# A change to a kernel

A Trainium2 kernel in raw Bass. Each change is traced through the code before it is run; then its result is given, and at the end why.

## The inputs

The reference program's inputs, by name, type and shape:

~~~text
x: float32 [32, 256, 256]
ctx_1024: float32 [32, 256, 256]
g_xattn: float32 [2]
g_ffn: float32 [2]
L0_xattn_Wq: float32 [256, 256]
L0_xattn_bq: float32 [256]
L0_xattn_Wk: float32 [256, 16]
L0_xattn_bk: float32 [16]
L0_xattn_Wv: float32 [256, 16]
L0_xattn_bv: float32 [16]
L0_xattn_Wo: float32 [256, 256]
L0_xattn_bo: float32 [256]
L0_ffn_norm1_w: float32 [256]
L0_ffn_w1: float32 [1024, 256]
L0_ffn_act_scale: float32 [1]
L0_ffn_act_bias: float32 [1]
L0_ffn_norm2_w: float32 [1024]
L0_ffn_w2: float32 [256, 1024]
L1_xattn_Wq: float32 [256, 256]
L1_xattn_Wkv: float32 [32, 256]
L1_xattn_Wc: float32 [256, 256]
L1_ffn_n1_w: float32 [256]
L1_ffn_n2_w: float32 [256]
L1_ffn_wq: float32 [256, 256]
L1_ffn_wk: float32 [256, 256]
L1_ffn_wv: float32 [256, 256]
L1_ffn_wo: float32 [256, 256]
L1_ffn_qn_w: float32 [16]
L1_ffn_kn_w: float32 [16]
L1_ffn_gate_w: float32 [4, 256]
L1_ffn_e0_up: float32 [512, 256]
L1_ffn_e0_down: float32 [256, 512]
L1_ffn_e1_w1: float32 [512, 256]
L1_ffn_e1_w2: float32 [512, 256]
L1_ffn_e1_down: float32 [256, 512]
L1_ffn_e2_l1: float32 [512, 256]
L1_ffn_e2_l2: float32 [512, 512]
L1_ffn_e2_l3: float32 [512, 512]
L1_ffn_e2_l4: float32 [256, 512]
L1_ffn_e3_down: float32 [256, 256]
L1_ffn_e3_up: float32 [512, 256]
L1_ffn_e3_out: float32 [256, 512]
~~~

## The kernel

This version passes the check below. Parts that the changes do not touch are left out, as marked.

~~~python
import concourse.bass as bass
from concourse import mybir
from contextlib import ExitStack
F32 = mybir.dt.float32
BF16 = mybir.dt.bfloat16
U32 = mybir.dt.uint32
ALU = mybir.AluOpType
ACT = mybir.ActivationFunctionType
AX = mybir.AxisListType
P = 128
B, S, D = 32, 256, 256
NT = B * S // P
H, DK = 16, 16
DC = D // P
HID1 = 1024
# ... lines 16 to 18 left out
LN_EPS, EPS_NORM, EPS_Q, EPS_RMS = 1e-5, 1e-8, 1e-5, 1.1920929e-07
RND = 12582912.0
NEG = -1e30
def sl(i, n):
    return bass.ds(i, n)
# ... lines 24 to 40 left out
class Kernel:
# ... lines 42 to 45 left out
    def build(self):
        nc = self.nc
        with ExitStack() as c:
            def sb(name, shape, dt=F32):
                return c.enter_context(nc.sbuf_tensor(name, shape, dt))
# ... lines 51 to 53 left out
            self.RRMS = sb("rrms", [P, NT])
# ... lines 55 to 61 left out
            self.PS = c.enter_context(nc.psum_tensor("psum", [P, 8, 512], F32))
# ... lines 63 to 66 left out
            with nc.sbuf_tensor("x_all", [P, NT, D], F32) as self.X:
# ... lines 68 to 73 left out
    def load_phase(self):
        nc, a = self.nc, self.a
        with ExitStack() as c:
            def sem(name):
                return c.enter_context(nc.semaphore("ld_" + name))
            x_in = [sem(f"x_in{n}") for n in range(4)]
            gates_in, ident, stats, gates = sem("gates_in"), sem("ident"), sem("stats"), sem("gates")
            marks = sem("marks")
            MARK = c.enter_context(nc.sbuf_tensor("select_column", [P, 1], F32))
            G = c.enter_context(nc.sbuf_tensor("gates_raw", [P, 4], F32))
# ... lines 84 to 122 left out
    def norm_params(self, eps, rms_eps, raw=False):
        nc = self.nc
        step, sq_in, sq_out = self.np_step, self.np_var, self.np_root
        roots_before, n_roots = self.np_roots, 1 if rms_eps is None else 2
        self.np_roots += n_roots
        V, T, R, U = (self.NORM[:, k] for k in range(4))
        st, v = self.ST, nc.vector
        def on_vector(dve):
# ... lines 131 to 142 left out
            mean, rstd, rrms = self.MEAN[:], self.RSTD[:], self.RRMS[:]
# ... lines 144 to 167 left out
    def mqa(self, kind):
# ... lines 169 to 172 left out
        with ExitStack() as c:
            def sb(name, shape, dt=F32):
                return c.enter_context(nc.sbuf_tensor(f"{L}_{name}", shape, dt))
            def sem(name):
                return c.enter_context(nc.semaphore(f"{L}_{name}"))
# ... lines 178 to 219 left out
            w_in, consts = sem("weights_in"), sem("consts")
# ... lines 221 to 224 left out
            ke_ready, qt_ready, vp_ready = sem("k_by_parity"), sem("q_by_parity"), sem("v_ones")
# ... lines 226 to 228 left out
            nm_step, rec_ready, stats = sem("neg_max_step"), sem("rec_ready"), sem("stats")
# ... lines 230 to 236 left out
            ITEMS = [x for x in ORDER if x[0] in "vTOPpN"]
            FIRST, LAST = 2, B - 4
            def there(i, x):
                if not isinstance(i, int):
                    return True
                if x == "NM1-":
                    return 0 <= i < B
                if x[-1] == "-":
                    return 1 <= i <= B
                if x[0] == "x":
                    return -1 <= i < B
                if x[0] == "t" or x in ("v0", "T0"):
                    return 0 <= i < B
                if x[0] == "s" or x in ("NM0", "NM1"):
                    return -1 <= i < B - 1
                if x == "N":
                    return -3 <= i < B - 3
                return -2 <= i < B - 2
# ... lines 255 to 263 left out
            NB = len(ITEMS)
# ... lines 265 to 283 left out
            def known(b, least):
                return not (isinstance(b, int) and b < least)
# ... lines 286 to 320 left out
                def step(s):
                    if there(s[0], "p0"):
                        ctx(at(s, 2))
                steps(sp.Fori, prologue, step, lambda s: None)
            @block.gpsimd
            def _(pool):
# ... lines 327 to 388 left out
                def bias(s):
                    b, _, _ = s
                    pool.wait_ge(xn_ready, b + 1)
                    xs = self.X[:, sl(2 * b, 2), :]
# ... lines 393 to 401 left out
                def step(s):
                    i = s[0]
                    if there(i, "s0"):
                        queries(at(s, 1))
                        ones(at(s, 1))
                    if there(i, "p0"):
                        split(at(s, 2))
                        keys(at(s, 2))
                        if not gathered:
                            bias(at(s, 2))
# ... lines 412 to 487 left out
                def step(s):
                    for x in PAIR_ACT[kind].split():
                        item(x, s)
# ... lines 491 to 495 left out
            def _(dve):
# ... lines 497 to 577 left out
                def post(s):
                    b = s[0] - 1
                    xs = self.X[:, sl(2 * b, 2), :]
# ... lines 581 to 617 left out
                def step(s):
                    for x in PAIR_DVE[kind].split():
                        item(x, s)
# ... lines 621 to 626 left out
            def _(pe):
                mm, tr = nc.tensor.matmul, nc.tensor.transpose
# ... lines 629 to 786 left out
                def step(s):
                    for x in ORDER:
                        item(x, s)
# ... lines 790 to 793 left out
    def mha(self):
        nc, a = self.nc, self.a
        norm_on_vector, norm_on_scalar = self.norm_params(LN_EPS, EPS_RMS)
        with ExitStack() as c:
            def sb(name, shape, dt=F32):
                return c.enter_context(nc.sbuf_tensor(f"d_{name}", shape, dt))
            def sem(name):
                return c.enter_context(nc.semaphore(f"d_{name}"))
# ... lines 802 to 807 left out
            SQ = sb("qk_sq", [P, 2, 2 * D])
# ... lines 809 to 830 left out
            YB = sb("y", [P, 2, D])
# ... lines 832 to 839 left out
            w_in, w_scaled, consts = sem("weights_in"), sem("w_scaled"), sem("consts")
# ... lines 841 to 843 left out
            sq_step, ms_ready, ln_ready, rt_ready = sem("sq_step"), sem("ms_ready"), sem("ln_ready"), sem("rt_ready")
            newton, qk_normed = sem("newton"), sem("qk_normed")
            split_step, ke_ready, qt_ready, vp_ready = sem("high_low"), sem("k_by_parity"), sem("q_by_parity"), sem("v_ones")
            sc_ready, sc_used = sem("scores_ready"), sem("scores_used")
            st_ready, exp_done = sem("scores_t_ready"), sem("exp_done")
            nm_step, rec_ready, stats = sem("neg_max_step"), sem("rec_ready"), sem("stats")
            xr_ready, x1_out = sem("xr_ready"), sem("x1_out")
            y_ready, y_out = sem("y_ready"), sem("y_out")
            ORDER = MHA_PE.split()
            ITEMS = [x for x in ORDER if x[0] in "vTOPpN"]
            FIRST, LAST = 2, B - 4
            EARLY = ("p0", "p1", "p2")
            def there(i, x):
                if not isinstance(i, int):
                    return True
                if x == "NM1-":
                    return 0 <= i < B
                if x[-1] == "-":
                    return 1 <= i <= B
                if x[0] == "t" or x == "v0":
                    return 0 <= i < B
                if x[0] == "x":
                    return -1 <= i < B
                if x[0] == "s" or x in ("NM0", "NM1"):
                    return -1 <= i < B - 1
                if x == "N":
                    return -4 <= i < B - 4
                if x in EARLY:
                    return -3 <= i < B - 3
                return -2 <= i < B - 2
# ... lines 874 to 883 left out
            NB = len(ITEMS)
# ... lines 885 to 903 left out
            def known(b, least):
                return not (isinstance(b, int) and b < least)
# ... lines 906 to 935 left out
                def step(s):
                    i = s[0]
                    if there(i, "PR-"):
                        store(s)
# ... lines 940 to 1008 left out
                def step(s):
                    i = s[0]
                    queries(s, 1)
                    if there(i, "s0"):
                        keys(at(s, 1), 1)
                        ones(at(s, 1))
                        queries(at(s, 1), 0)
                    if there(i, "p5"):
                        split(at(s, 2))
                        keys(at(s, 2), 0)
# ... lines 1019 to 1094 left out
                def step(s):
                    for x in MHA_ACT.split():
                        item(x, s)
# ... lines 1098 to 1102 left out
            def _(dve):
# ... lines 1104 to 1186 left out
                def post(s):
                    b = s[0] - 1
                    xs = self.X[:, sl(2 * b, 2), :]
                    dve.wait_ge(xr_ready, 2 * b + 2)
                    f = filled(dve, s, "PR-")
                    v.tensor_tensor(XR[:, :, M0:D], XR[:, :, M0:D], w_bank[f][:, 0:2 * MW].rearrange("p (t d) -> p t d", t=2), ALU.add).then_inc(free[f], 1)
# ... lines 1193 to 1195 left out
                    v.scalar_tensor_tensor(YB[:], XR[:], self.TG[:, 3:4], xs, ALU.mult, ALU.add).then_inc(y_ready, 1)
                    for t in range(2):
                        v.bn_stats(self.ST[:, sl(2 * b + t, 1), :].rearrange("p o s -> p (o s)"), XR[:, t, :]).then_inc(stats, 1)
# ... lines 1199 to 1226 left out
                def step(s):
                    for x in MHA_DVE.split():
                        item(x, s)
                def tail(s):
                    for x in ("T0-", "T1-", "PX-", "PR-"):
                        item(x, s)
                    dve.wait_ge(stats, 2 * B)
                steps(dve.Fori, prologue, step, tail)
            @block.tensor
            def _(pe):
                mm, tr = nc.tensor.matmul, nc.tensor.transpose
# ... lines 1238 to 1297 left out
                def scores_t(s, u):
                    b, j, n = s
                    m, c, r = u // 8, u // 4 % 2, u % 4
                    if u % 8 == 0:
                        pe.wait_ge(qt_ready, 6 * b + 3 * m + 3)
# ... lines 1303 to 1321 left out
                def both(s, slots):
                    runs = []
                    for u in slots:
                        if there(s[0], f"t{u}"):
                            runs.append(scores_t(s, u))
                        if there(s[0], f"s{u}"):
# ... lines 1328 to 1331 left out
                def values(s, x):
# ... lines 1333 to 1337 left out
                    for k in range(2):
                        first = k * P
                        for e in range(2):
                            for r in range(4):
                                g = 4 * half + r
                                cols = slice(512 + e * P, 512 + (e + 1) * P) if k else slice(e * S, (e + 1) * S)
                                i = mm(w_bank[f][32 * r:32 * r + 32, e * S + first:(e + 1) * S], VP[:, n, k, 2 * g + e, :], EX[:, g, cols],
                                       start=k == 0 and e == 0, stop=True, skip_group_check=True)
                    i.then_inc(full[f], 1)
                def item(x, s):
                    if not there(s[0], x):
# ... lines 1349 to 1355 left out
                    elif x in ("T0-", "T1-"):
# ... lines 1357 to 1362 left out
                        for u in range(4):
                            t_ = tr(w_bank[f][:, u * P:(u + 1) * P], OV[:, k, u * P:(u + 1) * P], self.IDF[:])
# ... lines 1365 to 1370 left out
                    elif x == "PR-":
                        evicted((s, "OT-"), s, x)
                        f = use(s, x)
                        for t in range(2):
                            for cc in range(DC):
                                t_ = mm(w_bank[f][:, t * MW:(t + 1) * MW], OT[:, cc, t * P:(t + 1) * P], Wo[:, cc], start=cc == 0, stop=cc == DC - 1)
                        t_.then_inc(full[f], 1)
                    elif x in ("NM0", "NM1-"):
# ... lines 1379 to 1381 left out
                        for u in range(4):
                            t_ = tr(w_bank_b[f][:, u * P:(u + 1) * P], NMS[:, m, u, :], self.IDB[:])
# ... lines 1384 to 1392 left out
                    item("NM0", started(-1))
                def step(s):
                    for x in ORDER:
                        item(x, s)
                def tail(s):
                    for x in ORDER:
                        if x[-1] == "-" and x != "NM1-":
                            item(x, s)
                steps(pe.Fori, prologue, step, tail)
    def bit_ffn(self):
# ... lines 1403 to 1408 stand in the diff
            def sem(name):
                return c.enter_context(nc.semaphore(f"b_{name}"))
            WF = sb("w_float", [P, 2, KH1 * HID1])
            W1 = sb("w1", [P, KH1, HID1], BF16)
            W2 = sb("w2", [P, KH2, D], BF16)
# ... lines 1414 to 1475 stand in the diff
                g.memset(ONES[:], 1.0).then_inc(ones, 1)
                g.memset(MINUS_RND[:], -RND).then_inc(ones, 1)
                pool.wait_ge(ones, 2)
            @block.scalar
            def _(act):
# ... lines 1481 to 1524 stand in the diff
                v = nc.vector
                norm_on_vector(dve)
                def setup_link(ins):
# ... lines 1528 to 1648 stand in the diff
            def _(pe):
                mm, tr = nc.tensor.matmul, nc.tensor.transpose
                pe.wait_ge(ones, 1)
                pe.wait_ge(sums, 2)
                mm(SB, ONES[:], WS[:], start=True, stop=True)
                w2_abs = R[:].rearrange("p n (k f) -> p (n k) f", f=512)
                for k in range(4):
# ... lines 1656 to 1699 stand in the diff
    def experts(self):
        nc, a = self.nc, self.a
        norm_on_vector, norm_on_scalar = self.norm_params(EPS_RMS, None, raw=True)
        NG, TG_ = NT // 4, 4
        plain = ("e3_up", "e2_l2", "e2_l3")
        blocks = {name: n for name, _, n in self.EXPERT_LAYERS}
        chunks = {name: n for name, n, _ in self.EXPERT_LAYERS}
        names = [name for name, _, _ in self.EXPERT_LAYERS]
        source = {"e2_l2": "e2_l1", "e3_up": "e3_down", "e2_l3": "e2_l2"}
        outs = [("e2_l4", "e2_l3", 2), ("e1_down", "e1_w2", 1), ("e0_down", "e0_up", 0), ("e3_out", "e3_up", 3)]
        NBLK = sum(blocks.values())
        NSPLIT = blocks["e2_l1"] + blocks["e3_down"] + blocks["e2_l2"]
        start_of, at = {}, 0
# ... lines 1713 to 1720 left out
        def known(g, least):
            return not (isinstance(g, int) and g < least)
        def more(g):
            return not (isinstance(g, int) and g == NG - 1)
        def steps(loop, step):
            for g in range(2):
                step(g, 0, g)
            with loop(1, NG // 2 - 1) as j:
# ... lines 1729 to 1732 left out
        with ExitStack() as c:
            def sb(name, shape, dt=F32):
                return c.enter_context(nc.sbuf_tensor(f"e_{name}", shape, dt))
            def sem(name):
                return c.enter_context(nc.semaphore(f"e_{name}"))
# ... lines 1738 to 1744 left out
            N2 = sb("n2", [P, DC])
            LG = sb("logits", [P, TG_, E])
            PAIRS = sb("pairs", [P, TG_, E, E])
            BEFORE = sb("before", [P, E, E])
# ... lines 1749 to 1753 left out
            XB = sb("x1", [P, TG_, D])
# ... lines 1755 to 1784 left out
            def _(sp):
                def rows_in(g):
                    sp.dma_start(XB[:], self.x1_rows[:, sl(4 * g, 4), :]).then_inc(xb_in, 16)
# ... lines 1788 to 1791 left out
                sp.dma_start(N2[:], a["E_n2"]).then_inc(const_in, 16)
                sp.dma_start(GR[:], a["E_gate"].rearrange("(c p) e -> p c e", p=P)).then_inc(const_in, 16)
                weights_in("e3_down", "e2_l1", "e3_up", "e2_l2", "e0_up", "e2_l3", "e1_w1", "e1_w2")
                def step(g, j, n):
                    if more(g):
                        sp.wait_ge(t_ready, 4 * g + 2)
                        rows_in(g + 1)
                    if known(g, 1):
                        sp.wait_ge(y_out, 16 * g)
                    sp.dma_start(Y[:], self.out_rows[:, sl(4 * g, 4), :]).then_inc(y_in, 16)
                    if isinstance(g, int) and g == 0:
                        sp.wait_ge(w_low, 2 * (len(names) - len(plain)))
                        for name, _, _ in outs:
                            sp.dma_start(WO[name], a["E_" + name][:, M0:].rearrange("(c p) h -> p c h", p=P)).then_inc(out_in, 16)
                    sp.wait_ge(o_used, 16 * g + 16)
                    sp.dma_start(self.out_rows[:, sl(4 * g, 4), :], Y[:]).then_inc(y_out, 16)
# ... lines 1808 to 1810 left out
            def _(pool):
                g = nc.gpsimd
                cn = [0]
                def const(ins):
                    cn[0] += 1
                    ins.then_inc(consts, 1)
# ... lines 1817 to 1824 left out
                for name in plain:
                    high, low = WT[name]
                    pool.wait_ge(raw_in[name], 16)
                    for cc in range(chunks[name]):
                        done += 1
                        pool.wait_ge(w_high_act, done)
                        g.tensor_tensor(low[:, cc], RAW[name][:, cc], high[:, cc].bitcast(F32), ALU.subtract).then_inc(w_low_pool, 1)
            @block.scalar
            def _(act):
                s_ = nc.scalar
                norm_on_scalar(act)
                def rows_t(g, cc):
                    act.wait_ge(t_ready, 4 * g + cc + 1)
                    s_.activation(XT[:, 0, cc], tb, ACT.Copy).then_inc(xt_high, 1)
                def logits_t(g):
                    act.wait_ge(t_ready, 4 * g + 3)
                    s_.activation(LT[:], tb, ACT.Copy).then_inc(tb_free, 1)
                def high(name):
                    act.wait_ge(raw_in[name], 16)
                    for cc in range(chunks[name]):
                        s_.activation(WT[name][0][:, cc], RAW[name][:, cc], ACT.Copy).then_inc(w_high_act, 1)
# ... lines 1846 to 1877 left out
            def _(dve):
# ... lines 1879 to 1881 left out
                def gate(ins):
                    gn[0] += 1
                    ins.then_inc(gate_step, 1)
# ... lines 1885 to 1890 left out
                def rows_low(g, cc):
                    dve.wait_ge(xt_high, 2 * g + cc + 1)
                    v.tensor_tensor(XT[:, 1, cc], tb, XT[:, 0, cc].bitcast(F32), ALU.subtract).then_inc(tb_free, 1)
# ... lines 1894 to 1896 left out
                def weights(name, done):
                    high, low = WT[name]
                    dve.wait_ge(raw_in[name], 16)
                    for cc in range(DC):
                        v.tensor_scalar(high[:, cc], RAW[name][:, cc], N2[:, cc:cc + 1], None, ALU.mult).then_inc(w_high, 1)
                    dve.wait_ge(w_high, done)
                    for cc in range(DC):
                        v.scalar_tensor_tensor(low[:, cc], RAW[name][:, cc], N2[:, cc:cc + 1], high[:, cc].bitcast(F32),
                                               ALU.mult, ALU.subtract).then_inc(w_low, 1)
# ... lines 1906 to 1995 left out
            def _(pe):
                mm = nc.tensor.matmul
# ... lines 1998 to 2106 left out
~~~

## The check

Each version is built for the chip and then run in the instruction-level simulator with its race detector on. The run must end, and the outputs must be finite and agree with the reference within bounds. A version can fail by a data race, a semaphore race, a deadlock, NaN or inf, wrong values, a read of memory that it has not written, or a refusal by the build. The simulator fills memory that was never written with NaN and refuses most reads of bytes that still belong to an earlier tile.

## Change 1, to the kernel above

~~~diff
--- before.py
+++ after.py
@@ -1403,6 +1403,8 @@
         nc, a = self.nc, self.a
         norm_on_vector, norm_on_scalar = self.norm_params(LN_EPS, EPS_NORM)
         KH1, KH2 = DC, HID1 // P
+        K = 4
+        NQ = NT // K
         with ExitStack() as c:
             def sb(name, shape, dt=F32):
                 return c.enter_context(nc.sbuf_tensor(f"b_{name}", shape, dt))
@@ -1414,62 +1416,67 @@
             N1 = sb("n1", [P, D])
             N2 = sb("n2", [P, HID1])
             AB = sb("act_scale_bias", [P, 2])
+            SIGN = sb("act_sign", [P, 1])
+            ROOT = sb("act_root", [P, 4])
+            BIAS = sb("act_bias_signed", [P, 1])
             ONES = sb("ones", [P, P])
+            MINUS_RND = sb("minus_rnd", [P, 1])
             WS = sb("w_sum", [P, 1])
             WM = sb("w_mean", [P, 2])
             WI = sb("w_scale", [P, 2])
             WG = sb("w2_mean_gate", [P, 1])
-            XB = sb("xb", [P, D])
-            QA = sb("qa", [P, D])
-            QB = sb("qb", [P, D], BF16)
-            QT = sb("qt", [P, KH1, P], BF16)
-            S1 = sb("s1", [P, 4])
-            C1 = sb("c1", [P, 2])
-            R = sb("r", [P, 2, HID1])
-            G = sb("g", [P, 2, HID1])
-            MINUS_RND = sb("minus_rnd", [P, 1])
+            XB = sb("xb", [P, K, D])
+            QA = sb("qa", [P, K, D])
+            QT = sb("qt", [P, K, KH1, P], BF16)
+            MX1 = sb("max1", [P, K])
+            S1 = sb("s1", [P, 3, K])
+            C1 = sb("c1", [P, 2, K])
+            R = sb("relu", [P, 2, HID1])
+            G = sb("g", [P, 2, K, HID1])
             SQ = sb("sq", [P, HID1])
-            S2 = sb("s2", [P, 12])
-            MSQ = sb("msq", [P, 1])
-            Y2 = sb("y2", [P, HID1])
-            Q2 = sb("q2", [P, HID1])
-            Q2B = sb("q2b", [P, HID1], BF16)
-            Q2T = sb("q2t", [P, KH2, P], BF16)
-            C2 = sb("c2", [P, 2])
+            MSQ = sb("sum_sq", [P, 2, K])
+            Y2 = sb("y2", [P, K, HID1])
+            MX2 = sb("max2", [P, K])
+            S2 = sb("s2", [P, 8, K])
+            C2 = sb("c2", [P, 2, K])
+            Q2 = sb("q2", [P, K, HID1])
+            Q2T = sb("q2t", [P, 2, KH2, P], BF16)
             PS = self.PS
-            TB = PS[:, 0, 0:P].bitcast(BF16)
+            TB = PS[:, 0, :]
             HB = [PS[:, 1 + 2 * n:3 + 2 * n, :] for n in range(2)]
-            T2B = PS[:, 5, :].bitcast(BF16)
-            YB = PS[:, 6, 0:D]
+            T2 = PS[:, 5:7, :].rearrange("p k f -> p (k f)")
+            YB = [PS[:, 7, n * D:(n + 1) * D] for n in range(2)]
             SB = PS[:, 7, 0:1]
             W2_COLS = PS[:, 1:5, :].rearrange("p k f -> p (k f)")
             w_in, ones, sums, w_sum, w_ready = sem("w_in"), sem("ones"), sem("sums"), sem("w_sum"), sem("w_ready")
-            q_ready, qt_ready, qt_evac = sem("q_ready"), sem("qt_psum"), sem("qt_sbuf")
-            h_ready, r_ready, g_ready, sq_ready = sem("h_ready"), sem("relu_ready"), sem("g_ready"), sem("sum_sq_ready")
-            ms_ready, root_ready, q2f_ready, y2_ready = sem("ms_ready"), sem("root_ready"), sem("q2_float_ready"), sem("y2_ready")
+            act_in, act_abs, act_root = sem("act_in"), sem("act_abs"), sem("act_root")
+            xb_ready, max1_ready, chain_f, qa_ready, c1_ready = sem("xb_ready"), sem("max1_ready"), sem("chain_f"), sem("qa_ready"), sem("c1_ready")
+            qt_ready, qt_evac, h_ready = sem("qt_psum"), sem("qt_sbuf"), sem("h_ready")
+            r_ready, g_ready, sq_ready = sem("relu_ready"), sem("g_ready"), sem("sum_sq_ready")
+            y2_ready, max2_ready, ms_ready, root_ready, chain_m = sem("y2_ready"), sem("max2_ready"), sem("ms_ready"), sem("root_ready"), sem("chain_m")
             q2_ready, q2t_ready, q2t_evac, y_ready, y_used = sem("q2_ready"), sem("q2t_psum"), sem("q2t_sbuf"), sem("y_ready"), sem("y_used")
-            c1_ready, front_step, back_step, stats = sem("c1_ready"), sem("front_step"), sem("back_step"), sem("stats")
+            stats = sem("stats")
             block = c.enter_context(nc.Block())
             def steps(loop, step):
-                for t in range(-2, 2):
-                    step(t, t % 2)
-                with loop(1, NT // 2 - 1) as j:
+                for p in range(-1, 2):
+                    step(p, p % 2)
+                with loop(1, NQ // 2 - 1) as j:
                     for n in range(2):
                         step(2 * j + n, n)
-                for t in range(NT - 2, NT + 2):
-                    step(t, t % 2)
-            def there(t, d):
-                return not isinstance(t, int) or 0 <= t + d < NT
+                for p in range(NQ - 2, NQ + 1):
+                    step(p, p % 2)
+            def there(p, d):
+                return not isinstance(p, int) or 0 <= p + d < NQ
             def known(t, least):
                 return not (isinstance(t, int) and t < least)
             @block.sync
             def _(sp):
+                sp.dma_start(N1[:], a["L0_ffn_norm1_w"][None, :].broadcast_to((P, D))).then_inc(act_in, 16)
                 sp.dma_start(WF[:, 0, :].rearrange("p (c h) -> p c h", c=KH1), a["B_w1"].rearrange("(c p) h -> p c h", p=P)).then_inc(w_in, 16)
                 sp.dma_start(WF[:, 1, :].rearrange("p (c h) -> p c h", c=KH2), a["B_w2"].rearrange("(c p) h -> p c h", p=P)).then_inc(w_in, 16)
-                sp.dma_start(N1[:], a["L0_ffn_norm1_w"][None, :].broadcast_to((P, D))).then_inc(w_in, 16)
-                sp.dma_start(N2[:], a["L0_ffn_norm2_w"][None, :].broadcast_to((P, HID1))).then_inc(w_in, 16)
                 sp.dma_start(AB[:, 0:1], a["L0_ffn_act_scale"][None, :].broadcast_to((P, 1))).then_inc(w_in, 16)
                 sp.dma_start(AB[:, 1:2], a["L0_ffn_act_bias"][None, :].broadcast_to((P, 1))).then_inc(w_in, 16)
+                sp.dma_start(N2[:], a["L0_ffn_norm2_w"][None, :].broadcast_to((P, HID1))).then_inc(w_in, 16)
             @block.gpsimd
             def _(pool):
                 g = nc.gpsimd
@@ -1481,44 +1488,61 @@
                 s_ = nc.scalar
                 norm_on_scalar(act)
                 act.wait_ge(ones, 2)
-                act.wait_ge(w_in, 16 * 6)
+                act.wait_ge(w_in, 16 * 5)
                 s_.activation(R[:].rearrange("p n h -> p (n h)"), WF[:, 1, :], ACT.Abs).then_inc(sums, 1)
-                def root(t):
-                    act.wait_ge(ms_ready, t + 1)
-                    s_.activation(S2[:, 1:2], S2[:, 0:1], ACT.Sqrt).then_inc(root_ready, 1)
-                def last(t):
+                act.wait_ge(act_abs, 2)
+                s_.activation(ROOT[:, 1:2], ROOT[:, 0:1], ACT.Sqrt).then_inc(act_root, 1)
+                def codes(u, pair):
+                    act.wait_ge(qt_ready, 2 * u + pair + 1)
+                    if known(u, 1):
+                        act.wait_ge(h_ready, 4 * (u - 1) + 2 * pair + 2)
+                    s_.activation(QT[:, 2 * pair:2 * pair + 2], TB.rearrange("p (k c q) -> p k c q", k=2, c=KH1), ACT.Identity,
+                                  bias=MINUS_RND[:]).then_inc(qt_evac, 1)
+                def root(p):
+                    act.wait_ge(ms_ready, p + 1)
+                    s_.activation(S2[:, 1], S2[:, 0], ACT.Sqrt).then_inc(root_ready, 1)
+                def codes2(q, k):
+                    t = 4 * q + k
                     act.wait_ge(q2t_ready, t + 1)
-                    s_.activation(Q2T[:], T2B.rearrange("p (c q) -> p c q", c=KH2), ACT.Copy).then_inc(q2t_evac, 1)
-                def relu(t, n):
-                    act.wait_ge(c1_ready, t + 1)
+                    if known(t, 2):
+                        act.wait_ge(y_ready, t - 1)
+                    s_.activation(Q2T[:, k % 2].rearrange("p c q -> p (c q)"), T2, ACT.Identity, bias=MINUS_RND[:]).then_inc(q2t_evac, 1)
+                def squares(u, n, k):
+                    t = 4 * u + k
+                    if k == 0:
+                        act.wait_ge(c1_ready, u + 1)
                     act.wait_ge(h_ready, t + 1)
                     if known(t, 2):
                         act.wait_ge(g_ready, t - 1)
-                    s_.activation(R[:, n].rearrange("p (k f) -> p k f", k=2), HB[n], ACT.Relu, scale=C1[:, n:n + 1]).then_inc(r_ready, 1)
-                def squares(t, n):
+                    s_.activation(R[:, k % 2].rearrange("p (k f) -> p k f", k=2), HB[k % 2], ACT.Relu, scale=C1[:, n, k:k + 1]).then_inc(r_ready, 1)
+                    act.wait_ge(r_ready, t + 1)
+                    if known(u, 2):
+                        act.wait_ge(y2_ready, 4 * (u - 2) + k + 1)
+                    s_.activation(G[:, n, k], R[:, k % 2], ACT.Square).then_inc(g_ready, 1)
                     act.wait_ge(g_ready, t + 1)
-                    s_.activation(SQ[:], G[:, n], ACT.Square, bias=AB[:, 1:2], accum_out=MSQ[:]).then_inc(sq_ready, 1)
-                def front(t):
-                    act.wait_ge(qt_ready, t + 1)
-                    s_.activation(QT[:], TB.rearrange("p (c q) -> p c q", c=KH1), ACT.Copy).then_inc(qt_evac, 1)
-                def middle(t):
-                    act.wait_ge(q2f_ready, t + 1)
-                    if known(t, 1):
-                        act.wait_ge(q2t_ready, t)
-                    s_.activation(Q2B[:], Q2[:], ACT.Identity, bias=MINUS_RND[:]).then_inc(q2_ready, 1)
-                def step(t, n):
-                    if there(t, 1):
-                        relu(t + 1, 1 - n)
-                    if there(t, 0):
-                        root(t)
-                    if there(t, -1):
-                        last(t - 1)
-                    if there(t, 2):
-                        front(t + 2)
-                    if there(t, 0):
-                        middle(t)
-                    if there(t, 1):
-                        squares(t + 1, 1 - n)
+                    if known(u, 2):
+                        act.wait_ge(ms_ready, u - 1)
+                    s_.activation(SQ[:], G[:, n, k], ACT.Square, bias=BIAS[:], accum_out=MSQ[:, n, k:k + 1]).then_inc(sq_ready, 1)
+                def step(p, n):
+                    if there(p, 1):
+                        codes(p + 1, 0)
+                        codes(p + 1, 1)
+                    if there(p, 0):
+                        root(p)
+                    if there(p, -1):
+                        codes2(p - 1, 0)
+                        codes2(p - 1, 1)
+                    if there(p, 1):
+                        squares(p + 1, 1 - n, 0)
+                    if there(p, -1):
+                        codes2(p - 1, 2)
+                    if there(p, 1):
+                        squares(p + 1, 1 - n, 1)
+                    if there(p, -1):
+                        codes2(p - 1, 3)
+                    if there(p, 1):
+                        squares(p + 1, 1 - n, 2)
+                        squares(p + 1, 1 - n, 3)
                 steps(act.Fori, step)
             @block.vector
             def _(dve):
@@ -1528,121 +1552,178 @@
                     self.np_steps += 1
                     ins.then_inc(self.np_step, 1)
                     dve.wait_ge(self.np_step, self.np_steps)
-                dve.wait_ge(w_in, 16 * 6)
+                NF, NM_ = 4, 10
+                def f_link(u, k, ins):
+                    ins.then_inc(chain_f, 1)
+                    dve.wait_ge(chain_f, NF * u + k)
+                def m_link(p, k, ins):
+                    ins.then_inc(chain_m, 1)
+                    dve.wait_ge(chain_m, NM_ * p + k)
+                def centred(u, k):
+                    t = 4 * u + k
+                    if known(u, 1):
+                        dve.wait_ge(qa_ready, 4 * u)
+                    v.scalar_tensor_tensor(XB[:, k], self.X[:, sl(t, 1), :].rearrange("p o d -> p (o d)"), self.MEAN[:, sl(t, 1)], N1[:],
+                                           ALU.subtract, ALU.mult).then_inc(xb_ready, 1)
+                def centred_max(u, k):
+                    dve.wait_ge(xb_ready, 4 * u + k + 1)
+                    if known(u, 1):
+                        dve.wait_ge(chain_f, NF * u)
+                    v.tensor_reduce(MX1[:, k:k + 1], XB[:, k], AX.X, ALU.max, apply_absolute_value=True).then_inc(max1_ready, 1)
+                def front(u, k):
+                    rrms = self.RRMS[:, sl(4 * u, K)]
+                    if k == 1:
+                        dve.wait_ge(max1_ready, 4 * u + 4)
+                        f_link(u, 1, v.tensor_tensor(S1[:, 0], MX1[:], rrms, ALU.mult))
+                    elif k == 2:
+                        f_link(u, 2, v.tensor_scalar(S1[:, 0], S1[:, 0], EPS_Q, None, ALU.max))
+                    elif k == 3:
+                        f_link(u, 3, v.reciprocal(S1[:, 1], S1[:, 0]))
+                    else:
+                        if known(u, 1):
+                            dve.wait_ge(qa_ready, 4 * u)
+                        f_link(u, 4, v.scalar_tensor_tensor(S1[:, 2], S1[:, 1], 127.0, rrms, ALU.mult, ALU.mult))
+                def scale1(u, n):
+                    if known(u, 2):
+                        dve.wait_ge(r_ready, 4 * (u - 2) + 4)
+                    v.tensor_scalar(C1[:, n], S1[:, 0], 1.0 / 127.0, ROOT[:, 3:4], ALU.mult, ALU.mult).then_inc(c1_ready, 1)
+                def quantise(u, k):
+                    if known(u, 1):
+                        dve.wait_ge(qt_ready, 2 * (u - 1) + k // 2 + 1)
+                    v.tensor_scalar(QA[:, k], XB[:, k], S1[:, 2, k:k + 1], RND, ALU.mult, ALU.add).then_inc(qa_ready, 1)
+                dve.wait_ge(act_in, 16)
+                for k in range(K):
+                    centred(0, k)
+                for k in range(K):
+                    centred_max(0, k)
+                for k in range(1, 5):
+                    front(0, k)
+                for k in range(K):
+                    quantise(0, k)
+                dve.wait_ge(w_in, 16 * 5)
                 v.tensor_reduce(WS[:], WF[:, 0, :], AX.X, ALU.add, apply_absolute_value=True).then_inc(sums, 1)
+                v.tensor_scalar(ROOT[:, 0:1], AB[:, 0:1], -1.0, None, ALU.mult).then_inc(act_abs, 1)
+                dve.wait_ge(act_abs, 1)
+                v.tensor_tensor(ROOT[:, 0:1], ROOT[:, 0:1], AB[:, 0:1], ALU.max).then_inc(act_abs, 1)
+                setup_link(v.tensor_scalar(SIGN[:], AB[:, 0:1], 0.0, 2.0, ALU.is_ge, ALU.mult))
+                setup_link(v.tensor_scalar(SIGN[:], SIGN[:], 1.0, None, ALU.subtract))
+                setup_link(v.tensor_scalar(BIAS[:], AB[:, 1:2], SIGN[:], None, ALU.mult))
+                setup_link(v.tensor_scalar(N2[:], N2[:], SIGN[:], None, ALU.mult))
+                dve.wait_ge(act_root, 1)
+                setup_link(v.tensor_scalar(ROOT[:, 2:3], ROOT[:, 1:2], 1e-30, None, ALU.max))
+                setup_link(v.reciprocal(ROOT[:, 3:4], ROOT[:, 2:3]))
+                setup_link(v.tensor_scalar(ROOT[:, 2:3], ROOT[:, 0:1], ROOT[:, 3:4], ROOT[:, 1:2], ALU.mult, ALU.add))
                 dve.wait_ge(w_sum, 1)
                 setup_link(v.tensor_reduce(WM[:, 1:2], W2_COLS, AX.X, ALU.add))
                 setup_link(v.tensor_copy(WM[:, 0:1], SB))
                 setup_link(v.tensor_scalar(WM[:], WM[:], 1.0 / (D * HID1), EPS_Q, ALU.mult, ALU.max))
                 setup_link(v.reciprocal(WI[:], WM[:]))
                 setup_link(v.tensor_scalar(WG[:], WM[:, 1:2], self.TG[:, 2:3], None, ALU.mult))
+                setup_link(v.tensor_scalar(ROOT[:, 3:4], ROOT[:, 2:3], 0.5, WM[:, 0:1], ALU.mult, ALU.mult))
+                scale1(0, 0)
                 for w, wq in ((0, W1), (1, W2)):
                     setup_link(v.tensor_scalar(WF[:, w, :], WF[:, w, :], WI[:, w:w + 1], RND, ALU.mult, ALU.add))
                     setup_link(v.tensor_scalar(WF[:, w, :], WF[:, w, :], RND, 1.0, ALU.subtract, ALU.min))
                     v.tensor_scalar(wq[:].rearrange("p c h -> p (c h)"), WF[:, w, :], -1.0, None, ALU.max).then_inc(w_ready, 1)
-                NF, NB = 7, 9
-                def y_update(t, n):
+                def y2(p, n, k):
+                    t = 4 * p + k
+                    dve.wait_ge(g_ready, t + 1)
+                    if known(p, 1):
+                        dve.wait_ge(q2_ready, 4 * (p - 1) + k + 1)
+                    v.scalar_tensor_tensor(Y2[:, k], G[:, n, k], BIAS[:], N2[:], ALU.add, ALU.mult).then_inc(y2_ready, 1)
+                def y2_max(p, k):
+                    dve.wait_ge(y2_ready, 4 * p + k + 1)
+                    if known(p, 1):
+                        dve.wait_ge(chain_m, NM_ * p)
+                    v.tensor_reduce(MX2[:, k:k + 1], Y2[:, k], AX.X, ALU.max, apply_absolute_value=True).then_inc(max2_ready, 1)
+                def mean_square(p, n):
+                    dve.wait_ge(sq_ready, 4 * p + 4)
+                    if known(p, 1):
+                        dve.wait_ge(chain_m, NM_ * p)
+                    v.tensor_scalar(S2[:, 0], MSQ[:, n], 1.0 / HID1, EPS_NORM, ALU.mult, ALU.add).then_inc(ms_ready, 1)
+                def middle(p, n, k):
+                    if k == 1:
+                        dve.wait_ge(root_ready, p + 1)
+                        m_link(p, 1, v.reciprocal(S2[:, 2], S2[:, 1]))
+                    elif k == 2:
+                        m_link(p, 2, v.tensor_tensor(S2[:, 3], S2[:, 2], S2[:, 2], ALU.mult))
+                    elif k == 3:
+                        m_link(p, 3, v.tensor_tensor(S2[:, 3], S2[:, 3], S2[:, 0], ALU.mult))
+                    elif k == 4:
+                        m_link(p, 4, v.tensor_scalar(S2[:, 3], S2[:, 3], -0.5, 1.5, ALU.mult, ALU.add))
+                    elif k == 5:
+                        m_link(p, 5, v.tensor_tensor(S2[:, 4], S2[:, 3], S2[:, 2], ALU.mult))
+                    elif k == 6:
+                        dve.wait_ge(max2_ready, 4 * p + 4)
+                        m_link(p, 6, v.tensor_tensor(S2[:, 5], MX2[:], S2[:, 4], ALU.mult))
+                    elif k == 7:
+                        m_link(p, 7, v.tensor_scalar(S2[:, 5], S2[:, 5], EPS_Q, None, ALU.max))
+                    elif k == 8:
+                        m_link(p, 8, v.reciprocal(S2[:, 6], S2[:, 5]))
+                    elif k == 9:
+                        if known(p, 1):
+                            dve.wait_ge(q2_ready, 4 * p)
+                        m_link(p, 9, v.scalar_tensor_tensor(S2[:, 7], S2[:, 6], 127.0, S2[:, 4], ALU.mult, ALU.mult))
+                    else:
+                        if known(p, 2):
+                            dve.wait_ge(y_used, 4 * (p - 1))
+                        m_link(p, 10, v.tensor_scalar(C2[:, n], S2[:, 5], 1.0 / 127.0, WG[:, 0:1], ALU.mult, ALU.mult))
+                def second(p, k):
+                    t = 4 * p + k
+                    if known(p, 1):
+                        dve.wait_ge(q2t_ready, 4 * (p - 1) + k + 1)
+                    v.tensor_scalar(Q2[:, k], Y2[:, k], S2[:, 7, k:k + 1], RND, ALU.mult, ALU.add).then_inc(q2_ready, 1)
+                def y_update(q, n, k):
+                    t = 4 * q + k
                     dve.wait_ge(y_ready, t + 1)
-                    dve.wait_ge(back_step, NB * (t + 1))
                     xs = self.X[:, sl(t, 1), :].rearrange("p o d -> p (o d)")
-                    v.scalar_tensor_tensor(xs, YB, C2[:, n:n + 1], xs, ALU.mult, ALU.add).then_inc(y_used, 1)
-                def y_stats(t):
+                    v.scalar_tensor_tensor(xs, YB[k % 2], C2[:, n, k:k + 1], xs, ALU.mult, ALU.add).then_inc(y_used, 1)
+                def y_stats(q, k):
+                    t = 4 * q + k
                     dve.wait_ge(y_used, t + 1)
                     v.bn_stats(self.ST[:, sl(t, 1), :].rearrange("p o s -> p (o s)"),
                                self.X[:, sl(t, 1), :].rearrange("p o d -> p (o d)")).then_inc(stats, 1)
-                def step(t, n):
-                    mid, fr, up, u = there(t, 0), there(t, 2), there(t, -2), t + 2
-                    def f(k, ins):
-                        ins.then_inc(front_step, 1)
-                    def f_after(k):
-                        dve.wait_ge(front_step, NF * u + k)
-                    def m(k, ins):
-                        ins.then_inc(back_step, 1)
-                    def m_after(k):
-                        dve.wait_ge(back_step, NB * t + k)
+                def step(p, n):
+                    mid, fr, up, u = there(p, 0), there(p, 2), there(p, -1), p + 2
                     if mid:
-                        dve.wait_ge(g_ready, t + 1)
-                        if known(t, 1):
-                            dve.wait_ge(q2f_ready, t)
-                        v.scalar_tensor_tensor(Y2[:], G[:, n], AB[:, 1:2], N2[:], ALU.add, ALU.mult).then_inc(y2_ready, 1)
+                        mean_square(p, n)
+                    for k in range(K):
+                        if mid:
+                            y2(p, n, k)
+                            y2_max(p, k)
+                        if up and k:
+                            y_update(p - 1, 1 - n, k - 1)
+                        if up and k > 1:
+                            y_stats(p - 1, k - 2)
+                    for k in range(K):
+                        if mid:
+                            middle(p, n, 2 * k + 1)
+                        if fr:
+                            centred(u, k)
+                        if mid:
+                            middle(p, n, 2 * k + 2)
+                        if fr:
+                            centred_max(u, k)
+                    if mid:
+                        middle(p, n, 9)
+                    if up:
+                        y_update(p - 1, 1 - n, 3)
+                    if mid:
+                        middle(p, n, 10)
+                    if up:
+                        y_stats(p - 1, 2)
+                    for k in range(K):
+                        if mid:
+                            second(p, k)
+                        if fr:
+                            front(u, k + 1)
                     if fr:
-                        if known(u, 1):
-                            dve.wait_ge(front_step, NF * u)
-                        f(1, v.tensor_scalar(XB[:], self.X[:, sl(u, 1), :].rearrange("p o d -> p (o d)"),
-                                             self.MEAN[:, sl(u, 1)], self.RRMS[:, sl(u, 1)], ALU.subtract, ALU.mult))
-                    if mid:
-                        dve.wait_ge(y2_ready, t + 1)
-                        if known(t, 1):
-                            dve.wait_ge(back_step, NB * t)
-                        m(1, v.tensor_reduce(S2[:, 2:3], Y2[:], AX.X, ALU.max, apply_absolute_value=True))
+                        scale1(u, n)
                     if up:
-                        y_update(t - 2, n)
-                    if mid:
-                        dve.wait_ge(sq_ready, t + 1)
-                        v.tensor_scalar(S2[:, 0:1], MSQ[:], 1.0 / HID1, EPS_NORM, ALU.mult, ALU.add).then_inc(ms_ready, 1)
+                        y_stats(p - 1, 3)
                     if fr:
-                        f_after(1)
-                        f(2, v.tensor_tensor(XB[:], XB[:], N1[:], ALU.mult))
-                    if fr:
-                        f_after(2)
-                        f(3, v.tensor_reduce(S1[:, 0:1], XB[:], AX.X, ALU.max, apply_absolute_value=True))
-                        f_after(3)
-                        if known(u, 1):
-                            dve.wait_ge(c1_ready, u)
-                        f(4, v.tensor_scalar(S1[:, 1:2], S1[:, 0:1], EPS_Q, None, ALU.max))
-                    if mid:
-                        dve.wait_ge(root_ready, t + 1)
-                        m(2, v.reciprocal(S2[:, 3:4], S2[:, 1:2]))
-                    if fr:
-                        f_after(4)
-                        f(5, v.reciprocal(S1[:, 3:4], S1[:, 1:2]))
-                    if mid:
-                        m_after(2)
-                        m(3, v.tensor_scalar(S2[:, 4:5], S2[:, 3:4], S2[:, 3:4], S2[:, 0:1], ALU.mult, ALU.mult))
-                    if fr:
-                        f_after(5)
-                        f(6, v.tensor_scalar(S1[:, 2:3], S1[:, 3:4], 127.0, None, ALU.mult))
-                    if mid:
-                        m_after(3)
-                        m(4, v.tensor_scalar(S2[:, 4:5], S2[:, 4:5], -0.5, 1.5, ALU.mult, ALU.add))
-                    if up:
-                        y_stats(t - 2)
-                    if fr:
-                        f_after(6)
-                        if known(u, 1):
-                            dve.wait_ge(q_ready, u)
-                        f(7, v.tensor_scalar(QA[:], XB[:], S1[:, 2:3], RND, ALU.mult, ALU.add))
-                    if mid:
-                        m_after(4)
-                        m(5, v.tensor_scalar(S2[:, 5:6], S2[:, 4:5], S2[:, 3:4], None, ALU.mult))
-                    if fr:
-                        f_after(7)
-                        if known(u, 1):
-                            dve.wait_ge(qt_ready, u)
-                        v.tensor_scalar(QB[:], QA[:], RND, None, ALU.subtract).then_inc(q_ready, 1)
-                    if mid:
-                        m_after(5)
-                        m(6, v.tensor_scalar(S2[:, 6:7], S2[:, 2:3], S2[:, 5:6], EPS_Q, ALU.mult, ALU.max))
-                    if mid:
-                        m_after(6)
-                        m(7, v.reciprocal(S2[:, 7:8], S2[:, 6:7]))
-                    if mid:
-                        m_after(7)
-                        m(8, v.tensor_scalar(S2[:, 8:9], S2[:, 7:8], 127.0, S2[:, 5:6], ALU.mult, ALU.mult))
-                    if fr:
-                        if known(u, 2):
-                            dve.wait_ge(r_ready, u - 1)
-                        v.tensor_scalar(C1[:, n:n + 1], S1[:, 1:2], 1.0 / 127.0, WM[:, 0:1], ALU.mult, ALU.mult).then_inc(c1_ready, 1)
-                    if mid:
-                        m_after(8)
-                        if known(t, 1):
-                            dve.wait_ge(q2_ready, t)
-                        v.tensor_scalar(Q2[:], Y2[:], S2[:, 8:9], RND, ALU.mult, ALU.add).then_inc(q2f_ready, 1)
-                    if mid:
-                        m(9, v.tensor_scalar(C2[:, n:n + 1], S2[:, 6:7], 1.0 / 127.0, WG[:, 0:1], ALU.mult, ALU.mult))
-                    if there(t, 1):
-                        dve.wait_ge(r_ready, t + 2)
-                        v.scalar_tensor_tensor(G[:, 1 - n], R[:, 1 - n], AB[:, 0:1], R[:, 1 - n], ALU.mult, ALU.mult).then_inc(g_ready, 1)
+                        for k in range(K):
+                            quantise(u, k)
                 steps(dve.Fori, step)
                 dve.wait_ge(stats, NT)
             @block.tensor
@@ -1656,44 +1737,62 @@
                     i = mm(PS[:, 1 + k, :], ONES[:], w2_abs[:, k], start=True, stop=True)
                 i.then_inc(w_sum, 1)
                 pe.wait_ge(w_ready, 2)
-                def front(t, n):
-                    pe.wait_ge(q_ready, t + 1)
-                    if known(t, 1):
-                        pe.wait_ge(qt_evac, t)
-                    for cc in range(KH1):
-                        i = tr(TB[:, cc * P:(cc + 1) * P], QB[:, cc * P:(cc + 1) * P], self.IDB[:])
+                def codes(u, pair):
+                    pe.wait_ge(qa_ready, 4 * u + 2 * pair + 2)
+                    if known(u, 1) or pair:
+                        pe.wait_ge(qt_evac, 2 * u + pair)
+                    for k in range(2):
+                        for cc in range(KH1):
+                            at = (2 * k + cc) * P
+                            i = tr(TB[:, at:at + P], QA[:, 2 * pair + k, cc * P:(cc + 1) * P], self.IDF[:])
                     i.then_inc(qt_ready, 1)
-                def front_product(t, n):
-                    pe.wait_ge(qt_evac, t + 1)
+                def first_product(u, k):
+                    t = 4 * u + k
+                    pe.wait_ge(qt_evac, 2 * u + k // 2 + 1)
                     if known(t, 2):
                         pe.wait_ge(r_ready, t - 1)
-                    for k in range(2):
+                    for h in range(2):
                         for cc in range(KH1):
-                            i = mm(HB[n][:, k, :], QT[:, cc], W1[:, cc, k * 512:(k + 1) * 512], start=cc == 0, stop=cc == KH1 - 1)
+                            i = mm(HB[k % 2][:, h, :], QT[:, k, cc], W1[:, cc, h * 512:(h + 1) * 512], start=cc == 0, stop=cc == KH1 - 1)
                     i.then_inc(h_ready, 1)
-                def last(t):
+                def codes2(q, k):
+                    t = 4 * q + k
                     pe.wait_ge(q2_ready, t + 1)
                     if known(t, 1):
                         pe.wait_ge(q2t_evac, t)
                     for cc in range(KH2):
-                        i = tr(T2B[:, cc * P:(cc + 1) * P], Q2B[:, cc * P:(cc + 1) * P], self.IDB[:])
+                        i = tr(T2[:, cc * P:(cc + 1) * P], Q2[:, k, cc * P:(cc + 1) * P], self.IDF[:])
                     i.then_inc(q2t_ready, 1)
-                def last_product(t):
+                def second_product(q, k):
+                    t = 4 * q + k
                     pe.wait_ge(q2t_evac, t + 1)
-                    if known(t, 1):
-                        pe.wait_ge(y_used, t)
+                    if known(t, 2):
+                        pe.wait_ge(y_used, t - 1)
                     for cc in range(KH2):
-                        i = mm(YB, Q2T[:, cc], W2[:, cc], start=cc == 0, stop=cc == KH2 - 1)
+                        i = mm(YB[k % 2], Q2T[:, k % 2, cc], W2[:, cc], start=cc == 0, stop=cc == KH2 - 1)
                     i.then_inc(y_ready, 1)
-                def step(t, n):
-                    if there(t, -1):
-                        last(t - 1)
-                    if there(t, 2):
-                        front(t + 2, n)
-                    if there(t, -1):
-                        last_product(t - 1)
-                    if there(t, 2):
-                        front_product(t + 2, n)
+                def step(p, n):
+                    new, up = there(p, 1), there(p, -1)
+                    if new:
+                        codes(p + 1, 0)
+                        codes(p + 1, 1)
+                    if up:
+                        codes2(p - 1, 0)
+                    if new:
+                        first_product(p + 1, 0)
+                    if up:
+                        codes2(p - 1, 1)
+                        second_product(p - 1, 0)
+                    if new:
+                        first_product(p + 1, 1)
+                    for k in range(2, K):
+                        if up:
+                            codes2(p - 1, k)
+                            second_product(p - 1, k - 1)
+                        if new:
+                            first_product(p + 1, k)
+                    if up:
+                        second_product(p - 1, 3)
                 steps(pe.Fori, step)
     EXPERT_LAYERS = (("e3_down", DC, 2), ("e2_l1", DC, 4), ("e3_up", 2, 4), ("e2_l2", 4, 4), ("e0_up", DC, 4),
                      ("e2_l3", 4, 4), ("e1_w1", DC, 4), ("e1_w2", DC, 4))
~~~

### Trace

1. Hunks, in order.
- K=4, NQ=16: work goes from single tiles to groups of four.
- Buffers: SIGN, ROOT, BIAS, MX1 and MX2 are new. XB, QA, QT, G, Y2, Q2, Q2T, S1, S2, C1, C2 and MSQ grow. QB and Q2B go.
- PSUM: TB is bank 0, HB banks 1-4, T2 banks 5-6. YB becomes two 256-column halves of bank 7, beside SB.
- Semaphores: act_*, chain_f, chain_m, max1_ready, max2_ready, qa_ready and xb_ready are new. `steps` runs p=-1..16.
- SP: N1 goes first on act_in; five loads stay on w_in.
- ACT: evicts codes, writes R, then squares into G and SQ.
- DVE: prologue for group 0, sign and root setup, new chains.
- PE: fp32 transposes with IDF, two products per tile, new order.

2. Space. Named large tensors per partition, in KiB: X 64, WF 16, W1 4, W2 4, N1 1, N2 4, XB 4, QA 4, QT 2, R 8, G 32, SQ 4, Y2 16, Q2 16, Q2T 4, ONES 0.5. That is 183.5 KiB. The Trainium skill gives about 208 KiB usable. The small persistent tensors are partly left out, but 24 KiB remain for them, so no overflow is visible.

3. Loop bounds. `range(-1, 2)` gives -1, 0, 1. `loop(1, NQ // 2 - 1)` is loop(1, 7), so j=1..6 and p=2..13. `range(NQ - 2, NQ + 1)` gives 14, 15, 16. Every group is visited once, and n is the parity of p. DVE prepares u=p+2 with parity n, and ACT calls `squares(p + 1, 1 - n, k)`, so C1, G and MSQ agree on the parity.

4. Setup. Does the sign trick preserve the value? ROOT[0]=|a|. SIGN is 2 or 0, minus 1. BIAS=b·sign, and N2 is multiplied by sign. G=(sqrt|a|·relu)², so (G+BIAS)·N2·sign equals (a·relu²+b)·N2. ROOT[2]=|a|/r+r is twice the refined root, and 0.5 restores it. act_abs reaches 2 before ACT's Sqrt, and act_root 1 precedes its reader. BIAS is read by ACT only after c1_ready 1, which DVE raises later than the BIAS link. w_in ends at 80, matching `16 * 5` on both readers. Whether `norm_on_vector` ends with a wait before `centred(0, 0)` reads MEAN is in left-out lines and stays out of the verdict.

5. Front chain. Group 0 brings chain_f to 4 and qa_ready to 4. For u=1, `centred` waits qa_ready 4 before replacing XB. Is S1[:,0] overwritten by `front(u, 1)` while `scale1(u-1)` still reads it, now that the old c1_ready wait is gone? For u=1, `scale1(0, 0)` precedes six weight instructions on DVE, some followed by np_step waits. For later u, `centred(u, 0)` waits for qa_ready 4u, raised by a quantise issued after scale1. The skill calls the VectorE queue strict FIFO, so completion of the later instruction covers the earlier read.

6. QA and QT. `quantise(u, k)` waits qt_ready 2(u-1)+k//2+1, the transpose of that pair. ACT's `codes(u, pair)` waits h_ready 4(u-1)+2·pair+2, the products that read the old pair. PE waits qt_evac 2u+pair before refilling bank 0. Operands are fp32 QA, fp32 IDF and fp32 TB; the bf16 narrowing happens in SBUF, where a 2-byte write is legal.

7. Middle chain. `middle` runs k=1..8 in pairs, then 9 and 10, so NM_=10 matches. At p=2, mean_square waits sq_ready 12 and chain_m 20. ACT's `squares(u, n, k)` waits ms_ready u-1, meaning MSQ of group u-2 was consumed, and y2_ready 4(u-2)+k+1 for G. R[k%2] is reused after g_ready t-1, the square of t-2. All same-parity reuses are covered.

8. Deadlock, PE step p=2: codes(3), codes2(1,0), first_product(3,0), codes2(1,1), second_product(1,0), first_product(3,1), codes2(1,2), second_product(1,1), first_product(3,2), and so on. first_product(3,2) waits r_ready 13 from squares(3,0). ACT issues squares(3,0) after codes2(1,0) and codes2(1,1), both already fed by PE. second_product(1,2) waits y_used 5, that is y_update(1,0); DVE reaches it in its step 2 after y2(2,0) and y2(2,1), whose g_ready values come from ACT step 1. codes2(1,3) on ACT waits y_ready 6, raised by second_product(1,1), earlier on PE. At p=16 only the up branches remain, with y_used and y_ready supplied in order. No cycle appears.

9. T2 and Q2T. PE's codes2 waits q2t_evac t before rewriting banks 5-6. ACT writes Q2T[k%2] after y_ready t-1. Each transpose covers 128 fp32 columns, so none crosses a bank. The W2 column sums in banks 1-4 are read by DVE before w_ready 2, and PE starts the HB products only after it.

10. Bank 7. The writer is `mm(YB[k % 2], Q2T[:, k % 2, cc], W2[:, cc], ...)` after `pe.wait_ge(y_used, t - 1)`. The reader is DVE's `scalar_tensor_tensor(xs, YB[k % 2], C2...)` after `dve.wait_ge(y_ready, t + 1)`. For t=5 PE waits y_used 4, so updates 0..3 are done. Update t=4 needs only y_ready 5, raised by product 4. Nothing makes product 5 wait for update 4: its other wait, q2t_evac 6, comes from ACT codes2(1,1), which waits only q2t_ready 6 and y_ready 4. Nothing makes update 4 wait for product 5 either.

11. Are these accesses disjoint enough? YB[0] is columns 0-255 and YB[1] columns 256-511, so bytes do not overlap; the wait on t-2 protects each half. Both halves are 1 KiB of one 2 KiB bank, on all 128 partitions and so every quadrant. The Trainium skill's PSUM page says a TensorE write and a VectorE read of one bank and quadrant at once raise a collision even at disjoint columns, and that guarding must be by bank. The removed code had one YB in bank 6 and waited `y_used, t`, which kept the two engines apart.

12. Does accumulation across halves add a further fault? `start=cc == 0` on YB[1] clears the bits for the whole bank. YB[0]'s eight-matmul group has already been issued to its end, since PE runs product 4 fully before product 5. Data is not cleared, so the values in YB[0] survive. The arithmetic is sound; the fault is only the unordered bank access.

13. Weighing. Waits, counts, parities, legality and algebra close. The one open place is bank 7: product t+1 may write while update t reads, repeated for most consecutive tiles. The overlap depends on schedule in time, but no semaphore orders the pair, which is what a race detector aware of banks would report. If the check compared bytes alone, the half-bank split would pass. The forecast is a PSUM bank conflict between `second_product` and `y_update`.

Verdict before the run: it fails with a data race (chance of passing: 35 in 100).

### Result

The version failed with a data race.

~~~text
PsumBankConflict: PSUM bank conflict (core 0): PE WRITE(psum) and the earlier DVE READ(psum) both use PSUM bank 7, partitions 0-31, and nothing orders them: the earlier instruction is DVE instruction #1362 and engine PE is only synchronized with DVE instructions through #1357.
Prior Instruction I-4928 : DVE TensorScalarPtr wait:S[b_y_ready]>=1 out=[dt.float32@x_all_set:[[16384, 128], [1, 256]]] in=[dt.float32@psum_set+3584:[[4096, 128], [1, 256]], dt.float32@b_c2_set:[[8, 128], [1, 1]], dt.float32@x_all_set:[[16384, 128], [1, 256]]] op0=AluOpType.mult reverse0=False op1=AluOpType.add reverse1=False apply_transpose=False is_tensor_scalar_addr=False is_scalar_tensor_tensor=True is_tensor_tensor_scan=False negate_second_output=False  update:S[b_y_used]++1
Current Instruction I-5868 :  PE Matmult wait:S[b_q2t_sbuf]>=2 out=[dt.float32@psum_set+3840:[[4096, 128], [1, 256]]] in=[dt.bfloat16@b_w2_set:[[2048, 128], [1, 256]], dt.bfloat16@b_q2t_set+1024:[[2048, 128], [1, 128]]] start_tensor_calc=True stop_tensor_calc=False tile_size=(128, 128) tile_position=(0, 0) 
~~~

## Trying a fix

Steps 10 and 11 found it. `y_ready>=1` at 3584 is update 0 reading YB[0]; `q2t_sbuf>=2` at 3840 is product 1 writing YB[1], both bank 7. PE needs `y_used` at t before product t; no bank is free for a second YB.

~~~diff
--- before.py
+++ after.py
@@ -1767,6 +1767,6 @@
                     t = 4 * q + k
                     pe.wait_ge(q2t_evac, t + 1)
-                    if known(t, 2):
-                        pe.wait_ge(y_used, t - 1)
+                    if known(t, 1):
+                        pe.wait_ge(y_used, t)
                     for cc in range(KH2):
                         i = mm(YB[k % 2], Q2T[:, k % 2, cc], W2[:, cc], start=cc == 0, stop=cc == KH2 - 1)
~~~

Product t now follows update t-1, and update t already follows product t through `y_ready`, so bank 7 alternates. The new risk is a cycle. Product 4(p-1)+1 needs `y_update(p - 1, 1 - n, 0)`, which DVE issues in step p after y2 work fed by ACT step p-1, and product 4(p-1) is already issued. The later slots and the last update follow likewise. Left-out lines and wrong values remain small risks. Chance of passing: 88 in 100.

The patched version passed the check.

The run confirms that an order between each product and the update before it clears the conflict with no deadlock; it was not run on a chip. The patch cures the fault: every product now waits for the preceding update, and `y_ready` already held the other direction. It gives up the overlap of product t+1 with update t, which the second `YB` half allowed. The printed lines show no other place to mend.

## Why change 1 failed

The deciding rule, in the message and on the Trainium skill's PSUM page, is that two engines must be ordered per bank and quadrant, not per byte. Before the change one `YB` sat in bank 6, and `pe.wait_ge(y_used, t)` held each product behind the preceding update.

A chip would be at risk too: by the skill page an actual overlap raises `PSUM_COLLISION` and can return wrong data. Not run on a chip.

The trace in hindsight. The forecast was right, and steps 10 and 11 decided it. Step 10 counted with product 5 and update 4; the message meets the same pattern first with product 1 and update 0, where `known(t, 2)` leaves PE without any `y_used` wait. Step 1's "beside SB" is inexact: `SB = PS[:, 7, 0:1]` is column 0 of `YB[0]`, and it does no harm because DVE copies `SB` before `w_ready` reaches 2. The result settles the doubt in step 13 about a check that "compared bytes alone": the checker compares banks. Step 2 could not total the left-out small tensors, and step 4 left the end of `norm_on_vector` open; the patched version passed, so neither is a failure in this check.

To carry over. When two engines access one PSUM bank in the same 32-partition quadrant, check that the two accesses are ordered, whether they read or write; disjoint columns do not suffice. Accesses in different banks, or in different quadrants of one bank, do not collide.
